# A change to a kernel

A Trainium2 kernel in raw Bass. Each change is traced through the code before it is run; then its result is given, and at the end why.

## The inputs

From the reference program:

~~~python
kernel_name = 'mk_recurrent_d1_jaxref_r8_e8dd9a'
~~~

The reference program's inputs, by name, type and shape:

~~~text
L0_attn_x: float32 [2, 2048, 128]
L0_attn_time_decay: float32 [16, 1]
L0_attn_time_first: float32 [16, 1]
L0_attn_time_mix: float32 [1, 1, 128]
L0_attn_Wk: float32 [128, 128]
L0_attn_Wv: float32 [128, 128]
L0_attn_Wr: float32 [128, 128]
L0_attn_Wo: float32 [128, 128]
L0_ffn_Wg: float32 [128, 8]
L0_ffn_bg: float32 [8]
L0_ffn_W1: float32 [8, 128, 512]
L0_ffn_b1: float32 [8, 512]
L0_ffn_W2: float32 [8, 512, 128]
L0_ffn_b2: float32 [8, 128]
~~~

## The kernel

This version passes the check below. Parts that the changes do not touch are left out, as marked.

~~~python
from contextlib import ExitStack
import concourse.bass as bass
from concourse import mybir
F32 = mybir.dt.float32
BF16 = mybir.dt.bfloat16
F16 = mybir.dt.float16
I32 = mybir.dt.int32
ALU = mybir.AluOpType
ACT = mybir.ActivationFunctionType
AX = mybir.AxisListType
P = 128
BATCH, T = 2, 2048
TOK = BATCH * T
NT = TOK // P
BLK = 512
TPB = BLK // P
NB = TOK // BLK
NBB = NB // BATCH
HEADS = 16
HEAD = P // HEADS
E = 8
HID = 512
HC = HID // P
RING = 8
SLOTS = NT + E - 1
TURNS = -(-SLOTS // RING)
NS = TURNS * RING
PROJECT_AFTER = 6
PROJECT_EVERY = 4
SPARE = NS * P
XLOADS = 8
STAT = 6
LN_EPS = 1e-5
# ... lines 34 to 42 stand in the diff
    def __init__(self, eng, sem):
        self.eng, self.sem, self.n = eng, sem, 0
    def link(self, ins, meanwhile=None):
        ins.then_inc(self.sem, 1)
        self.n = self.n + 1
        if meanwhile:
            meanwhile()
        self.eng.wait_ge(self.sem, self.n)
def mixture_kernel(nc, x, time_decay, time_first, time_mix, Wk, Wv, Wr, Wo, Wg, bg, W1, b1, W2, b2, out):
    ctx = ExitStack()
    with ctx:
        def sb(name, shape, dt=F32):
            return ctx.enter_context(nc.sbuf_tensor(name, shape, dt))
        def bank(name):
            return ctx.enter_context(nc.psum_tensor(name, [P, BLK], F32))
        def sem(name):
            return ctx.enter_context(nc.semaphore(name))
        xn_rows = nc.dram_tensor("xn_rows", [TOK, P], F32).ap()
        g_rows = nc.dram_tensor("g_rows", [TOK + SPARE, P], F32).ap()
        x_sb = sb("x_sb", [P, NT, P])
        xn_sb = sb("xn_sb", [P, NT, P])
        s_sb = xn_sb
        xnT = sb("xnT", [P, BATCH, T + 1])
        xmT = sb("xmT", [P, TOK])
        kef = xmT
        kT = sb("kT", [P, TOK])
        vT = sb("vT", [P, TOK])
        rT = sb("rT", [P, TOK])
        g_sb = kT[:, :].rearrange("p (n d) -> p n d", d=P)
        w1 = sb("w1", [P, E, HID])
# ... lines 73 to 80 stand in the diff
        bias_rows = sb("bias_rows", [BK, 2, P], BF16)
        same_row = sb("same_row", [P, BQ], BF16)
        pick2 = sb("pick2", [BK, E, P], BF16)
        tmix = sb("tmix", [P, 1])
        omt = sb("omt", [P, 1])
# ... lines 86 to 92 left out
        ytab = sb("ytab", [P, TAYLOR])
        ser = sb("ser", [P, 1])
        a_exp = sb("a_exp", [P, 1])
# ... lines 96 to 103 stand in the diff
        mdif = sb("mdif", [P, NT])
        var = sb("var", [P, NT])
        std = sb("std", [P, NT])
# ... lines 107 to 142 stand in the diff
        sidx = sb("sidx", [P, NS], I32)
        ecmp = sb("ecmp", [P, NS, E])
        esum = sb("esum", [P, NS])
        etab = sb("etab", [P, NS], I32)
        xg = [sb(f"xg{j}", [P, P]) for j in range(RING)]
        xgT = [sb(f"xgT{j}", [P, P]) for j in range(2)]
        w1e = [sb(f"w1e{j}", [P, HID]) for j in range(2)]
        gout = [sb(f"gout{j}", [P, P]) for j in range(RING)]
        z = sb("z", [P, 2, BLK + 1])
# ... lines 152 to 164 stand in the diff
        ld_w1 = sem("ld_w1")
        ld_w2 = sem("ld_w2")
        ld_dec = sem("ld_dec")
# ... lines 168 to 171 left out
        consts = sem("consts")
# ... lines 173 to 178 left out
        omt_ready = sem("omt_ready")
        wT_ps = sem("wT_ps")
        wT_ready = sem("wT_ready")
        var_ready = sem("var_ready")
        std_ready = sem("std_ready")
# ... lines 184 to 201 stand in the diff
        experts_ready = sem("experts_ready")
        kvr_ps = sem("kvr_ps")
        kvr_out = sem("kvr_out")
# ... lines 205 to 213 left out
        k_capped = sem("k_capped")
        kef_ready = sem("kef_ready")
        k_ready = sem("k_ready")
        rw_ready = sem("rw_ready")
        s_ps = sem("s_ps")
        s_ready = sem("s_ready")
        g_loaded = [sem(f"g_loaded{c}") for c in range(NB)]
# ... lines 221 to 228 stand in the diff
        g_v = g_rows[0:TOK, :].rearrange("(n p) d -> p n d", p=P)
        HALF = NT // 2
        block = ctx.enter_context(nc.Block())
        @block.sync
        def _(sp):
            for j in range(XLOADS):
                tiles = slice(j * NT // XLOADS, (j + 1) * NT // XLOADS)
                sp.dma_start(x_sb[:, tiles, :], x_v[:, tiles, :]).then_inc(ld_x[j], 16)
# ... lines 237 to 254 stand in the diff
                sp.wait_ge(scattered[j], 16 * len(range(j, SLOTS, RING)))
            sp.wait_ge(rw_ready, NB)
            for c in range(NB):
                tiles = slice(c * TPB, (c + 1) * TPB)
                sp.dma_start(g_sb[:, tiles, :], g_v[:, tiles, :]).then_inc(g_loaded[c], 16)
            for c in range(NB):
                sp.wait_ge(out_dve, c + 1)
                sp.dma_start(out_v[:, c * TPB:(c + 1) * TPB, :],
                             g_sb[:, c * TPB:(c + 1) * TPB, :]).then_inc(stored, 16)
            sp.wait_ge(stored, 16 * NB)
        @block.gpsimd
        def _(pool):
            g = nc.gpsimd
            step = Steps(pool, pool_step)
            g.memset(ones[:, :], 1.0).then_inc(ones_ready, 1)
            step.link(g.memset(ident[:, :], 0.0))
            g.affine_select(out=ident[:, :], in_=ident[:, :], compare_op=ALU.not_equal, fill=1.0, base=0,
                            pattern=[[-1, P]], channel_multiplier=1).then_inc(consts, 1)
            step.link(g.memset(same_row[:, :], 0.0))
            for m in range(0, P, BQ):
                ins = g.affine_select(out=same_row[:, :], in_=same_row[:, :], compare_op=ALU.not_equal, fill=1.0,
                                      base=-m, pattern=[[-1, BQ]], channel_multiplier=1)
# ... lines 277 to 286 stand in the diff
            g.memset(going[:, :, 0], 0.0).then_inc(consts, 1)
            g.memset(one8[:, :], 1.0).then_inc(consts, 1)
            g.memset(xnT[:, :, 0], 0.0).then_inc(consts, 1)
            for n in range(1, TAYLOR + 1):
                last = g.memset(minus_over_n[:, n - 1:n], -1.0 / n)
# ... lines 292 to 308 stand in the diff
            step.link(g.tensor_scalar(ytab[:, :], minus_over_n[:, :], ydec[:, 0:1], None, ALU.mult))
            g.tensor_scalar(large[:, :], small[:, :], -1.0, 1.0, ALU.mult, ALU.add)
            step.link(g.tensor_scalar(ser[:, :], ytab[:, TAYLOR - 1:TAYLOR], 1.0, None, ALU.add))
            for n in range(TAYLOR - 1, 0, -1):
                step.link(g.tensor_scalar(ser[:, :], ser[:, :], ytab[:, n - 1:n], 1.0, ALU.mult, ALU.add))
            g.tensor_tensor(ser[:, :], ser[:, :], small[:, :], ALU.mult)
            step.link(g.tensor_tensor(a_exp[:, :], a_exp[:, :], large[:, :], ALU.mult))
            g.tensor_tensor(a[:, :], a_exp[:, :], ser[:, :], ALU.add).then_inc(decay_ready, 1)
            for k in range(NB):
                if k % NBB == 0:
                    pool.wait_ge(ln_ready, k // NBB + 1)
                for j in range(2):
                    n = k * TPB + j
                    last = g.tensor_scalar(xn_sb[:, n, :], x_sb[:, n, :], rstd[:, n:n + 1], nbias[:, n:n + 1],
                                           ALU.mult, ALU.add)
                last.then_inc(xn_pool, 1)
# ... lines 325 to 328 left out
            step.link(g.tensor_tensor(bias_r[:, 1, :, :], bias_r[:, 0, :, :], bias_part[:, 1, :, :], ALU.subtract))
            step.link(g.tensor_copy(bias_part[:, 2, :, :], bias_r[:, 1, :, :]))
            for j in range(3):
                rows = slice(j * BQ, (j + 1) * BQ)
                ins = g.tensor_copy(bias_rows[rows, :, :], bias_part[rows, j, :, :])
            step.link(ins)
# ... lines 335 to 353 stand in the diff
                    pool.wait_ge(xgT_ps, s - RING + 1)
                g.indirect_dma_start(xg[j][:, :], None, xn_rows,
                                     bass.IndirectOffsetOnAxis(gidx[:, s:s + 1], 0)).then_inc(gathered[j], 16)
# ... lines 357 to 361 left out
            pool.wait_ge(gidx_ready, 1)
            pool.wait_ge(xn_stored, 16 * BATCH)
# ... lines 364 to 374 left out
        def _(dve):
            v = nc.vector
            step = Steps(dve, dve_step)
            with_stats, normalised = [0], [0]
            def stats_tile():
# ... lines 380 to 383 left out
                return v.bn_stats(stats[:, n, :], x_sb[:, n, :])
            def finish_stats(h, go_on):
                t = slice(h * HALF, (h + 1) * HALF)
                v.tensor_tensor(msum[:, t], stats[:, t, 1], stats[:, t, 4], ALU.add)
                step.link(v.tensor_tensor(mdif[:, t], stats[:, t, 1], stats[:, t, 4], ALU.subtract))
# ... lines 389 to 411 stand in the diff
                v.tensor_scalar(xn_sb[:, n, :], x_sb[:, n, :], rstd[:, n:n + 1], nbias[:, n:n + 1],
                                ALU.mult, ALU.add).then_inc(xn_dve, 1)
            def normalise_first_half():
                if normalised[0] < len(own_tiles) // 2:
                    normalise_tile()
            def mix_shifted(k):
                dve.wait_ge(mixed_a, k + 1)
                b, c = divmod(k, NBB)
                if c:
                    dve.wait_ge(xnT_ready, k + 1)
                v.scalar_tensor_tensor(out=xmT[:, k * BLK:(k + 1) * BLK], in0=xnT[:, b, c * BLK:(c + 1) * BLK],
                                       scalar=omt[:, 0:1], in1=xmT[:, k * BLK:(k + 1) * BLK],
                                       op0=ALU.mult, op1=ALU.add).then_inc(xm_ready, 1)
            while with_stats[0] < HALF:
                last = stats_tile()
            step.link(last)
            finish_stats(0, go_on=stats_tile)
            for _ in range(len(own_tiles) // 4):
                normalise_tile()
            while with_stats[0] < NT:
# ... lines 432 to 504 stand in the diff
                decay = a[:, 0:1].to_broadcast([P, BLK])
                n0 = step.n
# ... lines 507 to 513 stand in the diff
                                     ALU.mult, ALU.add).then_inc(dve_step, 1)
                dve.wait_ge(dve_step, n0 + KV)
                v.tensor_tensor_scan(zkv[:, 1:BLK + 1], decay, vT[:, here], zkv[:, 0:1],
                                     ALU.mult, ALU.add).then_inc(dve_step, 1)
                dve.wait_ge(dve_step, n0 + SCAN_K)
                dve.wait_ge(kef_ready, q + 1)
                v.tensor_tensor(den[:, :], kef[:, here], zk[:, 0:BLK], ALU.add).then_inc(dve_step, 1)
                dve.wait_ge(dve_step, n0 + SCAN_KV)
                v.scalar_tensor_tensor(out=num[:, :], in0=vT[:, here], scalar=ef[:, 0:1],
                                       in1=zkv[:, 0:BLK], op0=ALU.mult, op1=ALU.add).then_inc(dve_step, 1)
# ... lines 524 to 530 stand in the diff
                if q >= 2:
                    dve.wait_ge(s_ps, q - 1)
                v.tensor_tensor(rw[q % 2][:, half_a], signum[:, half_a], rden[:, half_a], ALU.mult)
                dve.wait_ge(dve_step, n0 + RDEN_B)
                v.tensor_tensor(rw[q % 2][:, half_b], signum[:, half_b], rden[:, half_b],
                                ALU.mult).then_inc(rw_ready, 1)
                step.n = n0 + RDEN_B
            dve.wait_ge(decay_ready, 1)
            for q in range(NB):
                if q % NBB == 0:
                    dve.wait_ge(k_ready, q // NBB + 1)
                attend(q)
            dve.wait_ge(s_ready, NB)
            for c in range(NB + 1):
                if c < NB:
                    cols = slice(c * TPB, (c + 1) * TPB)
                    dve.wait_ge(g_loaded[c], 16)
                    v.tensor_tensor(g_sb[:, cols, :], g_sb[:, cols, :], s_sb[:, cols, :],
                                    ALU.mult).then_inc(prod_ready, 1)
                if c:
                    cols = slice((c - 1) * TPB, c * TPB)
                    dve.wait_ge(prod_ready, c)
                    v.tensor_tensor(g_sb[:, cols, :], g_sb[:, cols, :], x_sb[:, cols, :],
                                    ALU.add).then_inc(out_dve, 1)
        @block.scalar
        def _(act):
            s = nc.scalar
            act.dma_start(tdec[:, :], time_decay.to_broadcast([HEADS, HEAD])).then_inc(ld_dec, 16)
# ... lines 559 to 599 stand in the diff
                act.wait_ge(act_step, 2)
                s.activation(kef[:, here], kT[:, here], ACT.Copy, bias=K_EPS, scale=ef[:, 0:1]
                             ).then_inc(kef_ready, 1)
            def copy_w1(n):
                e = act.value_load(etab[0:1, n:n + 1], min_val=0, max_val=E - 1)
                s.copy(w1e[n % 2][:, :], w1[:, bass.ds(e, 1), :].rearrange("p o h -> p (o h)")).then_inc(w1e_in, 1)
            def copy_xgT(n):
                act.wait_ge(xgT_ps, n + 1)
                s.copy(xgT[n % 2][:, :], psXg[n % 2][:, 0:P]).then_inc(layer1_in, 1)
# ... lines 609 to 624 left out
            act.wait_ge(kvr_ps, 3 * NB)
# ... lines 626 to 628 left out
            act.wait_ge(xn_stored, 16 * BATCH)
# ... lines 630 to 644 left out
        def _(pe):
            t = nc.tensor
            pe.wait_ge(ones_ready, 1)
# ... lines 648 to 704 stand in the diff
            def layer1(n, e):
                t.matmul(psH[n % 2][:, :], bias_rows[:, 0, :],
                         same_row[0:BK, bass.ds(e * HC, HC)].unsqueeze(2).to_broadcast([BK, HC, P]),
# ... lines 708 to 710 left out
                for c in range(HC):
                    cols = slice(c * P, (c + 1) * P)
                    last = t.matmul(psH[n % 2][:, cols], w1e[n % 2][:, cols], xgT[n % 2][:, :],
                                    start=False, stop=c == HC - 1)
                last.then_inc(hid_ps, 1)
            def layer2(n, e):
# ... lines 717 to 721 left out
                for c in range(HC):
                    cols = slice(c * P, (c + 1) * P)
                    last = t.matmul(psYe[n % 2][:, 0:P], hidT[n % 2][:, cols],
                                    w2[:, bass.ds(e * HC + c, 1), :].rearrange("p o d -> p (o d)"),
                                    start=False, stop=c == HC - 1)
                last.then_inc(y_ps, 1)
            def project(q):
# ... lines 729 to 731 left out
                for j in range(TPB):
                    last = t.matmul(psS[:, j * P:(j + 1) * P], rw[q % 2][:, j * P:(j + 1) * P], wT[:, 3, :],
                                    start=True, stop=True)
                last.then_inc(s_ps, 1)
# ... lines 736 to 741 left out
            pe.wait_ge(kvr_out, 3 * NB)
# ... lines 743 to 774 left out
~~~

## The check

Each version is built for the chip and then run in the instruction-level simulator with its race detector on. The run must end, and the outputs must be finite and agree with the reference within bounds. A version can fail by a data race, a semaphore race, a deadlock, NaN or inf, wrong values, a read of memory that it has not written, or a refusal by the build. The simulator fills memory that was never written with NaN and refuses most reads of bytes that still belong to an earlier tile.

## Change 1, to the kernel above

~~~diff
--- before.py
+++ after.py
@@ -34,9 +34,10 @@
 K_EPS = 1e-16
 K_CLAMP = 60.0
 WARM_UP = 36
-POOL_TILES = 5
 TAYLOR = 9
 SMALL_DECAY = 0.5
+ROUND = 12582912.0
+HALF_STEP = 127.0 / 256.0
 BQ = E * HC
 BK = 3 * BQ
 class Steps:
@@ -73,8 +74,11 @@
         w2 = sb("w2", [P, E * HC, P])
         wnat = sb("wnat", [P, 4, P])
         wT = sb("wT", [P, 4, P])
+        wTk = sb("wTk", [P, 2, P])
         wg = sb("wg", [P, E])
-        bgb = sb("bgb", [P, E])
+        wgpad = sb("wgpad", [P, TPB, P + 32])
+        bgp = sb("bgp", [P, 1])
+        lgT = sb("lgT", [P, BATCH, BLK])
         bias_nat = sb("bias_nat", [BK, 2, P])
         bias_r = sb("bias_r", [BK, 2, 2, P])
         bias_part = sb("bias_part", [BK, 3, 2, P], BF16)
@@ -96,8 +100,10 @@
         a = sb("a", [P, 1])
         ef = sb("ef", [P, 1])
         ident = sb("ident", [P, P])
-        upper = sb("upper", [P, P], BF16)
+        before_q = sb("before_q", [P, P], BF16)
         ones = sb("ones", [P, P], BF16)
+        ones_q = sb("ones_q", [P, P], BF16)
+        eps = sb("eps", [P, 1])
         keep = sb("keep", [P, NB])
         stats = sb("stats", [P, NT, STAT])
         msum = sb("msum", [P, NT])
@@ -107,36 +113,34 @@
         rstd = sb("rstd", [P, NT])
         newt = sb("newt", [P, NT])
         nbias = sb("nbias", [P, NT])
-        logit = sb("logit", [P, NT, E])
         lmax = sb("lmax", [P, NT])
         first = sb("first", [P, E])
-        wsel = sb("wsel", [P, NT, E])
+        wsel = sb("wsel", [P, BATCH, NT // 2, E])
         wmax = sb("wmax", [P, NT])
-        oh = sb("oh", [P, E, NT], BF16)
-        going = sb("going", [P, E, NT])
-        tot = sb("tot", [P, E, NT])
-        incl = sb("incl", [P, E, NT])
-        excl = sb("excl", [P, E, NT])
-        cnt_i = sb("cnt_i", [P, 2, E], I32)
+        oh = sb("oh", [P, BATCH, E, NT // 2], BF16)
+        cum = sb("cum", [P, BATCH, E, NT // 2], BF16)
+        going = sb("going", [P, E, NT // 2])
+        rsel = sb("rsel", [P, BATCH, E, NT // 2])
+        rank = sb("rank", [P, NT])
+        hi_up = sb("hi_up", [P, NT])
+        lo_h = sb("lo_h", [P, NT], F16)
+        tiles_up = sb("tiles_up", [P, E])
         tiles_f = sb("tiles_f", [P, E])
         one8 = sb("one8", [P, E])
         end_t = sb("end_t", [P, E])
-        base_s = sb("base_s", [P, E])
-        posw = sb("posw", [P, E, NT])
-        pos = sb("pos", [P, NT])
-        pos_i = sb("pos_i", [P, 3, NT], I32)
-        hi_f = sb("hi_f", [P, NT])
-        lo_f = sb("lo_f", [P, NT])
+        base_t = sb("base_t", [P, E])
+        bsel = sb("bsel", [P, BATCH, E, NT // 2])
+        base_n = sb("base_n", [P, NT])
+        hi_h = sb("hi_h", [P, NT], F16)
         iota_s = sb("iota_s", [P, NS])
         padrow = sb("padrow", [P, NS])
-        iota_h = sb("iota_h", [P, P], F16)
+        iota_f = sb("iota_f", [P, P])
+        iota_q = sb("iota_q", [P, P], F16)
         tokc = sb("tokc", [P, NT])
         ohlo = sb("ohlo", [P, NT, P], F16)
         ohhi_hidif = sb("ohhi_hidif", [P, 2, NT, NS], F16)
-        ohhi, hidif = ohhi_hidif[:, 0, :, :], ohhi_hidif[:, 1, :, :]
-        inv = sb("inv", [P, NS])
+        ohhi, is_hi = ohhi_hidif[:, 0, :, :], ohhi_hidif[:, 1, :, :]
         upper_half = sb("upper_half", [P, NS])
-        presence = sb("presence", [P, NS])
         gidx_f = sb("gidx_f", [P, NS])
         pad_f = sb("pad_f", [P, 2, NS])
         gidx = sb("gidx", [P, NS], I32)
@@ -152,13 +156,17 @@
         zk, zkv = z[:, 0, :], z[:, 1, :]
         ohhi_f = ohhi_hidif[:, :, :, :].rearrange("p a n s -> p (a n s)").bitcast(F32)
         hidT = [ohhi_f[:, m * HID:(m + 1) * HID] for m in range(2)]
-        rw = [sb(f"rw{m}", [P, BLK]) for m in range(2)]
+        xnT_f = xnT[:, :, :].rearrange("p b t -> p (b t)")
+        rw = [xnT_f[:, m * BLK:(m + 1) * BLK] for m in range(2)]
         ohlo_f = ohlo[:, :, :].rearrange("p n s -> p (n s)").bitcast(F32)
         den, rden, num, signum = (ohlo_f[:, m * BLK:(m + 1) * BLK] for m in range(4))
         psX, psH0, psH1, psT0, psT1, psY, psS, psG = [bank(f"ps{i}") for i in range(8)]
         psH, psT = [psH0, psH1], [psT0, psT1]
         psXg, psYe = [psX, psT0], [psY, psT1]
-        psK = [psH0, psH1, psY]
+        psK = [psY, psH0, psH1]
+        psL = [psH0, psH1]
+        psB = [psG, psS]
+        psR, psW = psX, psY
         ld_x = [sem(f"ld_x{j}") for j in range(XLOADS)]
         ld_proj = sem("ld_proj")
         ld_small = sem("ld_small")
@@ -184,18 +192,21 @@
         ln_ready = sem("ln_ready")
         xn_pool = sem("xn_pool")
         xn_dve = sem("xn_dve")
+        xn_act = sem("xn_act")
         xn_stored = sem("xn_stored")
         xnT_ps = sem("xnT_ps")
         xnT_ready = sem("xnT_ready")
         mixed_a = sem("mixed_a")
         xm_ready = sem("xm_ready")
+        wg_ready = sem("wg_ready")
+        ld_bg = sem("ld_bg")
+        logits_ps = sem("logits_ps")
+        lg_ready = sem("lg_ready")
+        wTk_ready = sem("wTk_ready")
         gates = sem("gates")
         oh_ready = sem("oh_ready")
-        prefix_ready = sem("prefix_ready")
-        slots_ready = sem("slots_ready")
+        rank_ps = sem("rank_ps")
         onehots = sem("onehots")
-        onehots_pool = sem("onehots_pool")
-        hidif_ready = sem("hidif_ready")
         inv_ps = sem("inv_ps")
         gidx_ready = sem("gidx_ready")
         idx_ready = sem("idx_ready")
@@ -221,8 +232,11 @@
         prod_ready = sem("prod_ready")
         out_dve = sem("out_dve")
         stored = sem("stored")
-        NCONST_TOKC = 11
-        NCONST = 14
+        NCONST = 15
+        DOUBLED = range(NBB, NB)
+        KVR = ([(0, c) for c in range(NBB)] + [(1, c) for c in range(NBB)] + [(0, c) for c in DOUBLED] +
+               [(1, c) for c in range(NBB, NB)] + [(2, c) for c in range(NB)])
+        AFTER_KVR = {pair: m + 1 for m, pair in enumerate(KVR)}
         x_v = x.rearrange("b (n p) d -> p (b n) d", p=P)
         out_v = out.rearrange("b (n p) d -> p (b n) d", p=P)
         xn_v = xn_rows.rearrange("(n p) d -> p n d", p=P)
@@ -237,18 +251,21 @@
             for t, w in enumerate((Wk, Wv, Wr, Wo)):
                 sp.dma_start(wnat[:, t, :], w).then_inc(ld_proj, 16)
             sp.wait_ge(bias_clear, 1)
+            for j in range(TPB):
+                sp.dma_start(bgp[j * 32:j * 32 + E, :], bg.rearrange("(e o) -> e o", o=1)).then_inc(ld_bg, 16)
             for j in range(3):
                 sp.dma_start(bias_nat[j * BQ:(j + 1) * BQ, 0, :],
                              b1.rearrange("e (c h) -> (e c) h", h=P)).then_inc(ld_bias, 16)
                 sp.dma_start(bias_nat[j * BQ:j * BQ + E, 1, :], b2).then_inc(ld_bias, 16)
-            sp.wait_ge(ld_small, 16 * 3)
+            sp.wait_ge(ld_small, 16 * 2)
             sp.wait_ge(ld_proj, 16 * 4)
             sp.wait_ge(ld_bias, 16 * 6)
             sp.dma_start(w1[:, :, :], W1.rearrange("e d h -> d e h")).then_inc(ld_w1, 16)
             sp.dma_start(w2[:, :, :], W2.rearrange("e (c p) d -> p (e c) d", p=P)).then_inc(ld_w2, 16)
             for b in range(BATCH):
                 sp.wait_ge(xn_pool, NBB * (b + 1))
-                sp.wait_ge(xn_dve, 2 * NBB * (b + 1))
+                sp.wait_ge(xn_dve, NBB * (b + 1))
+                sp.wait_ge(xn_act, NBB * (b + 1))
                 sp.dma_start(xn_v[:, b * HALF:(b + 1) * HALF, :],
                              xn_sb[:, b * HALF:(b + 1) * HALF, :]).then_inc(xn_stored, 16)
             for j in range(RING):
@@ -277,10 +294,14 @@
                 if m + BQ < P:
                     step.link(ins)
             ins.then_inc(same_row_ready, 1)
+            g.memset(bgp[:, :], 0.0)
             g.memset(bias_nat[:, 1, :], 0.0).then_inc(bias_clear, 1)
-            step.link(g.memset(upper[:, :], 1.0))
-            g.affine_select(out=upper[:, :], in_=upper[:, :], compare_op=ALU.is_gt, fill=0.0, base=0,
+            step.link(g.memset(wgpad[:, :, :], 0.0))
+            step.link(g.memset(before_q[:, :], 0.0))
+            g.affine_select(out=before_q[:, :], in_=before_q[:, :], compare_op=ALU.is_gt, fill=-1.0 / P, base=0,
                             pattern=[[1, P]], channel_multiplier=-1).then_inc(consts, 1)
+            g.memset(ones_q[:, :], 1.0 / P).then_inc(consts, 1)
+            g.memset(eps[:, :], LN_EPS).then_inc(consts, 1)
             step.link(g.memset(keep[:, :], 1.0))
             g.memset(keep[:, :].rearrange("p (b k) -> p b k", b=BATCH)[:, :, 0], 0.0).then_inc(consts, 1)
             step.link(g.memset(going[:, :, :], 1.0))
@@ -292,17 +313,19 @@
             last.then_inc(consts, 1)
             g.iota(first[:, :], pattern=[[-1, E]], base=E, channel_multiplier=0,
                    allow_small_or_imprecise_dtypes=True).then_inc(consts, 1)
-            g.iota(iota_h[:, :], pattern=[[1, P]], base=0, channel_multiplier=0,
-                   allow_small_or_imprecise_dtypes=True).then_inc(consts, 1)
+            step.link(g.iota(iota_f[:, :], pattern=[[1, P]], base=0, channel_multiplier=0,
+                             allow_small_or_imprecise_dtypes=True))
+            g.tensor_scalar(iota_q[:, :], iota_f[:, :], -1.0 / P, None, ALU.mult).then_inc(consts, 1)
             g.iota(iota_s[:, :], pattern=[[1, NS]], base=0, channel_multiplier=0,
                    allow_small_or_imprecise_dtypes=True).then_inc(consts, 1)
-            g.iota(tokc[:, :], pattern=[[P, NT]], base=-TOK // 2, channel_multiplier=1,
-                   allow_small_or_imprecise_dtypes=True).then_inc(consts, 1)
-            pool.wait_ge(consts, NCONST_TOKC)
+            step.link(g.iota(tokc[:, :], pattern=[[P, NT]], base=-TOK // 2, channel_multiplier=1,
+                             allow_small_or_imprecise_dtypes=True))
             g.tensor_scalar(tokc[:, NT // 2:], tokc[:, NT // 2:], 1.0, None, ALU.add).then_inc(consts, 1)
-            g.iota(padrow[:, :], pattern=[[P, NS]], base=TOK, channel_multiplier=1,
+            g.iota(padrow[:, :], pattern=[[P, NS]], base=TOK // 2, channel_multiplier=1,
                    allow_small_or_imprecise_dtypes=True).then_inc(consts, 1)
             g.memset(z[:, :, :], 0.0).then_inc(consts, 1)
+            pool.wait_ge(ld_small, 16 * 2)
+            g.tensor_copy(wgpad[:, :, 0:E], wg[:, :].unsqueeze(1).to_broadcast([P, TPB, E])).then_inc(wg_ready, 1)
             pool.wait_ge(dec_ready, 1)
             step.link(g.tensor_scalar(ydec[:, :], dec[:, :], SMALL_DECAY, None, ALU.min))
             g.tensor_scalar(small[:, :], dec[:, :], SMALL_DECAY, None, ALU.is_le)
@@ -335,19 +358,6 @@
             g.tensor_tensor(pick2[:, :, :], bias_rows[:, 1, :].unsqueeze(1).to_broadcast([BK, E, P]),
                             same_row[0:BK, 0:E].unsqueeze(2).to_broadcast([BK, E, P]), ALU.mult
                             ).then_inc(bias_ready, 1)
-            def cap_keys(b):
-                here = slice(b * T, (b + 1) * T)
-                pool.wait_ge(kvr_out, (b + 1) * NBB)
-                g.tensor_scalar(kT[:, here], kT[:, here], K_CLAMP, None, ALU.min).then_inc(k_capped, 1)
-            cap_keys(0)
-            pool.wait_ge(slots_ready, 1)
-            g.tensor_tensor(hidif[:, :, :], iota_s[:, :].unsqueeze(1).to_broadcast([P, NT, NS]),
-                            hi_f[:, :].unsqueeze(2).to_broadcast([P, NT, NS]), ALU.subtract
-                            ).then_inc(hidif_ready, 1)
-            cap_keys(1)
-            for n in range(NT - POOL_TILES, NT):
-                last = g.tensor_scalar(ohlo[:, n, :], iota_h[:, :], lo_f[:, n:n + 1], None, ALU.is_equal)
-            last.then_inc(onehots_pool, 1)
             def gather(s):
                 j = s % RING
                 if s >= RING:
@@ -389,23 +399,23 @@
                 v.tensor_tensor(var[:, t], stats[:, t, 2], stats[:, t, 5], ALU.add)
                 step.link(v.scalar_tensor_tensor(out=newt[:, t], in0=mdif[:, t], scalar=0.25, in1=mdif[:, t],
                                                  op0=ALU.mult, op1=ALU.mult), go_on)
-                step.link(v.scalar_tensor_tensor(out=var[:, t], in0=var[:, t], scalar=1.0 / P, in1=newt[:, t],
-                                                 op0=ALU.mult, op1=ALU.add), go_on)
-                v.tensor_scalar(var[:, t], var[:, t], LN_EPS, None, ALU.add).then_inc(var_ready, 1)
+                v.scalar_tensor_tensor(out=var[:, t], in0=var[:, t], scalar=1.0 / P, in1=newt[:, t],
+                                       op0=ALU.mult, op1=ALU.add).then_inc(var_ready, 1)
                 go_on()
                 go_on()
                 dve.wait_ge(var_ready, h + 1)
                 dve.wait_ge(std_ready, h + 1)
                 step.link(v.reciprocal(rstd[:, t], std[:, t]), go_on)
                 step.link(v.tensor_tensor(newt[:, t], rstd[:, t], rstd[:, t], ALU.mult), go_on)
-                step.link(v.tensor_tensor(newt[:, t], newt[:, t], var[:, t], ALU.mult), go_on)
+                step.link(v.scalar_tensor_tensor(out=newt[:, t], in0=var[:, t], scalar=LN_EPS, in1=newt[:, t],
+                                                 op0=ALU.add, op1=ALU.mult), go_on)
                 step.link(v.tensor_scalar(newt[:, t], newt[:, t], -0.5, 1.5, ALU.mult, ALU.add), go_on)
                 step.link(v.tensor_tensor(rstd[:, t], rstd[:, t], newt[:, t], ALU.mult), go_on)
                 v.scalar_tensor_tensor(out=nbias[:, t], in0=msum[:, t], scalar=-0.5, in1=rstd[:, t],
                                        op0=ALU.mult, op1=ALU.mult).then_inc(ln_ready, 1)
                 go_on()
                 dve.wait_ge(ln_ready, h + 1)
-            own_tiles = [n for n in range(NT) if n % TPB >= 2]
+            own_tiles = [n for n in range(NT) if n % TPB == 3]
             def normalise_tile():
                 n = own_tiles[normalised[0]]
                 normalised[0] += 1
@@ -432,73 +442,90 @@
                 last = stats_tile()
             step.link(last)
             finish_stats(1, go_on=normalise_first_half)
-            dve.wait_ge(ld_small, 16 * 3)
+            while normalised[0] < len(own_tiles):
+                normalise_tile()
+            dve.wait_ge(ld_small, 16 * 2)
             v.tensor_scalar(omt[:, :], tmix[:, :], -1.0, 1.0, ALU.mult, ALU.add).then_inc(omt_ready, 1)
-            for k in range(NB // 2, NB):
-                normalise_tile()
-                normalise_tile()
-                if k == NB // 2:
-                    dve.wait_ge(omt_ready, 1)
-                mix_shifted(k - NB // 2)
-            for k in range(NB // 2, NB):
-                mix_shifted(k)
-            dve.wait_ge(gates, NB)
-            gate_ps = psG[:, 0:NT * E].rearrange("p (n e) -> p n e", e=E)
-            step.link(v.tensor_tensor(logit[:, :, :], gate_ps, bgb[:, :].unsqueeze(1).to_broadcast([P, NT, E]),
-                                      ALU.add))
-            step.link(v.tensor_reduce(lmax[:, :], logit[:, :, :], AX.X, ALU.max))
-            step.link(v.tensor_tensor(wsel[:, :, :], logit[:, :, :],
-                                      lmax[:, :].unsqueeze(2).to_broadcast([P, NT, E]), ALU.is_equal))
-            step.link(v.tensor_tensor(wsel[:, :, :], wsel[:, :, :],
-                                      first[:, :].unsqueeze(1).to_broadcast([P, NT, E]), ALU.mult))
-            step.link(v.tensor_reduce(wmax[:, :], wsel[:, :, :], AX.X, ALU.max))
-            ins = v.tensor_tensor(oh[:, :, :].rearrange("p e n -> p n e"), wsel[:, :, :],
-                                  wmax[:, :].unsqueeze(2).to_broadcast([P, NT, E]), ALU.is_equal)
-            ins.then_inc(oh_ready, 1)
-            dve.wait_ge(oh_ready, 1)
-            dve.wait_ge(prefix_ready, 1)
-            EN = E * NT
-            flat = lambda t: t[:, :, :].rearrange("p e n -> p (e n)")
-            step.link(v.tensor_copy(flat(tot), psS[:, EN:2 * EN]))
-            step.link(v.tensor_tensor_scan(flat(incl), flat(going), flat(tot), 0.0, ALU.mult, ALU.add))
-            v.tensor_tensor(flat(excl), flat(incl), flat(tot), ALU.subtract)
-            step.link(v.tensor_scalar(cnt_i[:, 0, :], incl[:, :, NT - 1], float(P - 1), None, ALU.add))
-            step.link(v.tensor_scalar(cnt_i[:, 1, :], cnt_i[:, 0, :], 7, None, ALU.logical_shift_right))
-            step.link(v.tensor_copy(tiles_f[:, :], cnt_i[:, 1, :]))
+            HN = NT // 2
+            def pick_experts(h):
+                t = slice(h * HN, (h + 1) * HN)
+                logit = psB[h][:, :].rearrange("p (i j c) -> p j i c", i=TPB, j=NBB)[:, :, :, 0:E]
+                grid = lambda a: a.rearrange("p (j i) -> p j i", i=TPB).unsqueeze(3).to_broadcast([P, NBB, TPB, E])
+                dve.wait_ge(gates, h + 1)
+                step.link(v.tensor_reduce(lmax[:, t].rearrange("p (j i) -> p j i", i=TPB), logit, AX.X, ALU.max))
+                step.link(v.tensor_tensor(wsel[:, h, :, :].rearrange("p (j i) e -> p j i e", i=TPB), logit,
+                                          grid(lmax[:, t]), ALU.is_equal))
+                step.link(v.tensor_tensor(wsel[:, h, :, :], wsel[:, h, :, :],
+                                          first[:, :].unsqueeze(1).to_broadcast([P, HN, E]), ALU.mult))
+                step.link(v.tensor_reduce(wmax[:, t], wsel[:, h, :, :], AX.X, ALU.max))
+                step.link(v.tensor_tensor(oh[:, h, :, :].rearrange("p e n -> p n e"), wsel[:, h, :, :],
+                                          wmax[:, t].unsqueeze(2).to_broadcast([P, HN, E]), ALU.is_equal))
+                v.tensor_tensor_scan(cum[:, h, :, :].rearrange("p e n -> p (e n)"),
+                                     going[:, :, :].rearrange("p e n -> p (e n)"),
+                                     oh[:, h, :, :].rearrange("p e n -> p (e n)"), 0.0,
+                                     ALU.mult, ALU.add).then_inc(oh_ready, 1)
+            def place_rows(h):
+                t = slice(h * HN, (h + 1) * HN)
+                dve.wait_ge(rank_ps, h + 1)
+                step.link(v.tensor_tensor(rsel[:, h, :, :],
+                                          psR[:, h * E * HN:(h + 1) * E * HN].rearrange("p (e n) -> p e n", e=E),
+                                          oh[:, h, :, :], ALU.mult))
+                step.link(v.tensor_reduce(rank[:, t], rsel[:, h, :, :].rearrange("p e n -> p n e"), AX.X, ALU.add))
+                step.link(v.tensor_scalar(hi_up[:, t], rank[:, t], -HALF_STEP, ROUND, ALU.add, ALU.add))
+                step.link(v.scalar_tensor_tensor(out=lo_h[:, t], in0=hi_up[:, t], scalar=ROUND, in1=rank[:, t],
+                                                 op0=ALU.subtract, op1=ALU.subtract))
+            def rows_onehot(h):
+                t = slice(h * HN, (h + 1) * HN)
+                return v.tensor_tensor(ohlo[:, t, :], iota_q[:, :].unsqueeze(1).to_broadcast([P, HN, P]),
+                                       lo_h[:, t].unsqueeze(2).to_broadcast([P, HN, P]), ALU.is_equal)
+            pick_experts(0)
+            dve.wait_ge(omt_ready, 1)
+            mix_shifted(0)
+            mix_shifted(1)
+            place_rows(0)
+            rows_onehot(0)
+            mix_shifted(2)
+            pick_experts(1)
+            mix_shifted(3)
+            place_rows(1)
+            step.link(v.tensor_scalar(tiles_up[:, :], psR[:, NT * E:NT * E + E], HALF_STEP, ROUND, ALU.add, ALU.add))
+            step.link(v.tensor_scalar(tiles_f[:, :], tiles_up[:, :], ROUND, None, ALU.subtract))
             step.link(v.tensor_tensor_scan(end_t[:, :], one8[:, :], tiles_f[:, :], 0.0, ALU.mult, ALU.add))
-            step.link(v.tensor_tensor(base_s[:, :], end_t[:, :], tiles_f[:, :], ALU.subtract))
-            step.link(v.tensor_scalar(base_s[:, :], base_s[:, :], float(P), None, ALU.mult))
-            step.link(v.tensor_tensor(flat(posw), psS[:, 0:EN], flat(excl), ALU.add))
-            step.link(v.tensor_tensor(posw[:, :, :], posw[:, :, :],
-                                      base_s[:, :].unsqueeze(2).to_broadcast([P, E, NT]), ALU.add))
-            step.link(v.tensor_tensor(posw[:, :, :], posw[:, :, :], oh[:, :, :], ALU.mult))
-            step.link(v.tensor_reduce(pos[:, :], posw[:, :, :].rearrange("p e n -> p n e"), AX.X, ALU.add))
-            step.link(v.tensor_copy(pos_i[:, 0, :], pos[:, :]))
-            v.tensor_scalar(pos_i[:, 1, :], pos_i[:, 0, :], 7, None, ALU.logical_shift_right)
-            step.link(v.tensor_scalar(pos_i[:, 2, :], pos_i[:, 0, :], P - 1, None, ALU.bitwise_and))
-            v.tensor_copy(hi_f[:, :], pos_i[:, 1, :])
-            v.tensor_copy(lo_f[:, :], pos_i[:, 2, :]).then_inc(slots_ready, 1)
-            dve.wait_ge(slots_ready, 1)
-            for n in range(NT - POOL_TILES):
-                v.tensor_scalar(ohlo[:, n, :], iota_h[:, :], lo_f[:, n:n + 1], None, ALU.is_equal)
-            dve.wait_ge(hidif_ready, 1)
-            v.scalar_tensor_tensor(out=ohhi[:, :, :], in0=hidif[:, :, :], scalar=0.0,
-                                   in1=tokc[:, :].unsqueeze(2).to_broadcast([P, NT, NS]),
-                                   op0=ALU.is_equal, op1=ALU.mult).then_inc(onehots, 1)
+            step.link(v.tensor_tensor(base_t[:, :], end_t[:, :], tiles_f[:, :], ALU.subtract))
+            step.link(v.tensor_tensor(bsel[:, :, :, :], oh[:, :, :, :],
+                                      base_t[:, :].unsqueeze(1).unsqueeze(3).to_broadcast([P, BATCH, E, HN]), ALU.mult))
+            step.link(v.tensor_reduce(base_n[:, :].rearrange("p (h n) -> p h n", h=BATCH),
+                                      bsel[:, :, :, :].rearrange("p h e n -> p h n e"), AX.X, ALU.add))
+            step.link(v.scalar_tensor_tensor(out=hi_h[:, :], in0=hi_up[:, :], scalar=ROUND, in1=base_n[:, :],
+                                             op0=ALU.subtract, op1=ALU.add))
+            step.link(v.tensor_tensor(is_hi[:, :, :], iota_s[:, :].unsqueeze(1).to_broadcast([P, NT, NS]),
+                                      hi_h[:, :].unsqueeze(2).to_broadcast([P, NT, NS]), ALU.is_equal))
+            v.tensor_tensor(ohhi[:, :, :], is_hi[:, :, :], tokc[:, :].unsqueeze(2).to_broadcast([P, NT, NS]), ALU.mult)
+            rows_onehot(1).then_inc(onehots, 1)
             step.link(v.tensor_tensor(ecmp[:, :, :], iota_s[:, :].unsqueeze(2).to_broadcast([P, NS, E]),
                                       end_t[:, :].unsqueeze(1).to_broadcast([P, NS, E]), ALU.is_ge))
             step.link(v.tensor_reduce(esum[:, :], ecmp[:, :, :], AX.X, ALU.add))
             v.tensor_scalar(etab[:, :], esum[:, :], float(E - 1), None, ALU.min).then_inc(experts_ready, 1)
             dve.wait_ge(inv_ps, 1)
-            step.link(v.tensor_copy(inv[:, :], psG[:, 0:NS]))
-            v.tensor_scalar(upper_half[:, :], inv[:, :], 0.0, None, ALU.is_gt)
-            v.tensor_scalar(pad_f[:, 0, :], inv[:, :], 0.0, None, ALU.is_equal)
-            step.link(v.tensor_scalar(presence[:, :], inv[:, :], 0.0, float(TOK // 2), ALU.not_equal, ALU.mult))
-            step.link(v.tensor_tensor(gidx_f[:, :], inv[:, :], upper_half[:, :], ALU.subtract))
-            step.link(v.tensor_tensor(gidx_f[:, :], gidx_f[:, :], presence[:, :], ALU.add))
-            v.tensor_copy(gidx[:, :], gidx_f[:, :]).then_inc(gidx_ready, 1)
+            inv = psG[:, 0:NS]
+            step.link(v.tensor_scalar(upper_half[:, :], inv, 0.0, None, ALU.is_gt))
+            v.scalar_tensor_tensor(out=gidx[:, :], in0=inv, scalar=float(TOK // 2), in1=upper_half[:, :],
+                                   op0=ALU.add, op1=ALU.subtract).then_inc(gidx_ready, 1)
+            v.tensor_scalar(pad_f[:, 0, :], inv, 0.0, None, ALU.is_equal)
+            step.link(v.scalar_tensor_tensor(out=gidx_f[:, :], in0=inv, scalar=float(TOK // 2), in1=upper_half[:, :],
+                                             op0=ALU.add, op1=ALU.subtract))
             step.link(v.tensor_tensor(pad_f[:, 1, :], padrow[:, :], pad_f[:, 0, :], ALU.mult))
             v.tensor_tensor(sidx[:, :], pad_f[:, 1, :], gidx_f[:, :], ALU.add).then_inc(idx_ready, 1)
+            def cap_keys(b):
+                here = slice(b * T, (b + 1) * T)
+                dve.wait_ge(kvr_out, AFTER_KVR[0, (b + 1) * NBB - 1])
+                v.tensor_scalar(kT[:, here], kT[:, here], K_CLAMP, None, ALU.min).then_inc(k_capped, 1)
+            mix_shifted(4)
+            mix_shifted(5)
+            cap_keys(0)
+            mix_shifted(6)
+            mix_shifted(7)
+            cap_keys(1)
             def attend(q):
                 here = slice(q * BLK, (q + 1) * BLK)
                 half_a, half_b = slice(0, BLK // 2), slice(BLK // 2, BLK)
@@ -507,7 +534,7 @@
                 CARRY, KV, SCAN_K, SCAN_KV, DEN, NUM, RDEN_A, SIGNUM, RDEN_B = range(1, 10)
                 v.tensor_scalar(z[:, :, 0:1], z[:, :, BLK:BLK + 1], keep[:, q:q + 1], None,
                                 ALU.mult).then_inc(dve_step, 1)
-                dve.wait_ge(kvr_out, NB + q + 1)
+                dve.wait_ge(kvr_out, AFTER_KVR[1, q])
                 v.tensor_tensor(vT[:, here], kT[:, here], vT[:, here], ALU.mult).then_inc(dve_step, 1)
                 dve.wait_ge(dve_step, n0 + CARRY)
                 v.tensor_tensor_scan(zk[:, 1:BLK + 1], decay, kT[:, here], zk[:, 0:1],
@@ -524,7 +551,7 @@
                 dve.wait_ge(dve_step, n0 + DEN)
                 v.reciprocal(rden[:, half_a], den[:, half_a]).then_inc(dve_step, 1)
                 dve.wait_ge(dve_step, n0 + NUM)
-                dve.wait_ge(kvr_out, 2 * NB + q + 1)
+                dve.wait_ge(kvr_out, AFTER_KVR[2, q])
                 v.tensor_tensor(signum[:, :], num[:, :], rT[:, here], ALU.mult).then_inc(dve_step, 1)
                 v.reciprocal(rden[:, half_b], den[:, half_b]).then_inc(dve_step, 1)
                 dve.wait_ge(dve_step, n0 + SIGNUM)
@@ -559,41 +586,77 @@
             act.dma_start(tfir[:, :], time_first.to_broadcast([HEADS, HEAD])).then_inc(ld_dec, 16)
             act.dma_start(tmix[:, :], time_mix.rearrange("a b d -> d (a b)")).then_inc(ld_small, 16)
             act.dma_start(wg[:, :], Wg).then_inc(ld_small, 16)
-            act.dma_start(bgb[:, :], bg.rearrange("(o e) -> o e", o=1).to_broadcast([P, E])).then_inc(ld_small, 16)
             def deviation(h):
                 t = slice(h * HALF, (h + 1) * HALF)
                 act.wait_ge(var_ready, h + 1)
-                s.activation(std[:, t], var[:, t], ACT.Sqrt).then_inc(std_ready, 1)
+                s.activation(std[:, t], var[:, t], ACT.Sqrt, bias=eps[:, 0:1]).then_inc(std_ready, 1)
             act.wait_ge(ld_dec, 16 * 2)
             s.activation(dec[:, :], tdec[:, :], ACT.Exp).then_inc(act_step, 1)
             s.activation(ef[:, :], tfir[:, :], ACT.Exp).then_inc(act_step, 1)
             act.wait_ge(act_step, 1)
             s.activation(a_exp[:, :], dec[:, :], ACT.Exp, scale=-1.0).then_inc(dec_ready, 1)
-            deviation(0)
-            act.wait_ge(ld_small, 16 * 3)
-            for k in range(NB):
+            def normalise(k):
+                n = k * TPB + 2
+                act.wait_ge(ln_ready, k // NBB + 1)
+                s.activation(xn_sb[:, n, :], x_sb[:, n, :], ACT.Identity, bias=nbias[:, n:n + 1],
+                             scale=rstd[:, n:n + 1]).then_inc(xn_act, 1)
+            def copy_xnT(k):
                 b, c = divmod(k, NBB)
                 act.wait_ge(xnT_ps, k + 1)
                 s.copy(xnT[:, b, 1 + c * BLK:1 + (c + 1) * BLK], psT[k % 2][:, :]).then_inc(xnT_ready, 1)
-                s.mul(xmT[:, k * BLK:(k + 1) * BLK], psT[k % 2][:, :], tmix[:, 0:1]).then_inc(mixed_a, 1)
-                if k == 1:
-                    deviation(1)
-                if k == 3:
-                    act.wait_ge(wT_ps, 1)
-                    s.copy(wT[:, :, :].rearrange("p t d -> p (t d)"), psX[:, :]).then_inc(wT_ready, 1)
-            for m in range(3 * NB):
-                t, c = divmod(m, NB)
+            def mix_here(k):
+                b, c = divmod(k, NBB)
+                act.wait_ge(xnT_ready, k + 1)
+                s.mul(xmT[:, k * BLK:(k + 1) * BLK], xnT[:, b, 1 + c * BLK:1 + (c + 1) * BLK],
+                      tmix[:, 0:1]).then_inc(mixed_a, 1)
+            def copy_logits(h):
+                act.wait_ge(logits_ps, h + 1)
+                s.activation(lgT[:, h, :], psL[h][:, :], ACT.Identity, bias=bgp[:, 0:1]).then_inc(lg_ready, 1)
+            act.wait_ge(consts, NCONST)
+            deviation(0)
+            for k in range(NBB):
+                normalise(k)
+            copy_xnT(0)
+            copy_xnT(1)
+            deviation(1)
+            copy_xnT(2)
+            copy_xnT(3)
+            for k in range(NBB, NB):
+                normalise(k)
+            act.wait_ge(ld_bg, 16 * TPB)
+            copy_logits(0)
+            copy_xnT(4)
+            copy_xnT(5)
+            act.wait_ge(ld_small, 16 * 2)
+            mix_here(0)
+            copy_xnT(6)
+            mix_here(1)
+            copy_xnT(7)
+            mix_here(2)
+            copy_logits(1)
+            mix_here(3)
+            act.wait_ge(wT_ps, 1)
+            s.copy(wT[:, :, :].rearrange("p t d -> p (t d)"), psW[:, :]).then_inc(wT_ready, 1)
+            s.mul(wTk[:, 0, :], psW[:, 0:P], tmix[:, 0:1])
+            act.wait_ge(omt_ready, 1)
+            s.mul(wTk[:, 1, :], psW[:, 0:P], omt[:, 0:1]).then_inc(wTk_ready, 1)
+            def exp_keys(b):
+                half = slice(b * T, (b + 1) * T)
+                act.wait_ge(k_capped, b + 1)
+                s.activation(kT[:, half], kT[:, half], ACT.Exp).then_inc(k_ready, 1)
+            for m, (t, c) in enumerate(KVR):
                 here = slice(c * BLK, (c + 1) * BLK)
                 act.wait_ge(kvr_ps, m + 1)
                 if t < 2:
                     s.copy((kT, vT)[t][:, here], psK[m % 3][:, :]).then_inc(kvr_out, 1)
                 else:
                     s.activation(rT[:, here], psK[m % 3][:, :], ACT.Sigmoid).then_inc(kvr_out, 1)
-                if m == 2 * NB - 1:
-                    for b in range(BATCH):
-                        half = slice(b * T, (b + 1) * T)
-                        act.wait_ge(k_capped, b + 1)
-                        s.activation(kT[:, half], kT[:, half], ACT.Exp).then_inc(k_ready, 1)
+                if m < NBB:
+                    mix_here(NBB + m)
+                if (t, c) == (1, NBB + 1):
+                    exp_keys(0)
+                if (t, c) == (1, NB - 1):
+                    exp_keys(1)
             def scale_k(q):
                 here = slice(q * BLK, (q + 1) * BLK)
                 act.wait_ge(k_ready, q // NBB + 1)
@@ -648,57 +711,95 @@
             for m in range(WARM_UP):
                 t.matmul(psS[:, :], ones[:, :], ones[:, 0:1].to_broadcast([P, BLK]), start=True, stop=True)
             pe.wait_ge(consts, NCONST)
-            def logits(k):
-                b, c = divmod(k, NBB)
-                pe.wait_ge(xnT_ready, k + 1)
-                for j in range(TPB):
-                    n = k * TPB + j
-                    c0 = 1 + c * BLK + j * P
-                    last = t.matmul(psG[:, n * E:(n + 1) * E], xnT[:, b, c0:c0 + P], wg[:, :],
-                                    start=True, stop=True)
-                last.then_inc(gates, 1)
-            for k in range(NB):
+            def transposes(k):
                 pe.wait_ge(xn_pool, k + 1)
-                pe.wait_ge(xn_dve, 2 * (k + 1))
+                pe.wait_ge(xn_act, k + 1)
+                pe.wait_ge(xn_dve, k + 1)
                 if k >= 2:
-                    pe.wait_ge(mixed_a, k - 1)
+                    pe.wait_ge(xnT_ready, k - 1)
                 for j in range(TPB):
                     last = t.transpose(psT[k % 2][:, j * P:(j + 1) * P], xn_sb[:, k * TPB + j, :], ident[:, :])
                 last.then_inc(xnT_ps, 1)
-                if k == 1:
-                    pe.wait_ge(ld_small, 16 * 3)
-                if k == 2:
-                    pe.wait_ge(ld_proj, 16 * 4)
-                    for m in range(4):
-                        last = t.transpose(psX[:, m * P:(m + 1) * P], wnat[:, m, :], ident[:, :])
-                    last.then_inc(wT_ps, 1)
-                if k:
-                    logits(k - 1)
-            logits(NB - 1)
+            def logits(k):
+                h, j = divmod(k, NBB)
+                if k == 0:
+                    pe.wait_ge(wg_ready, 1)
+                pe.wait_ge(xnT_ready, k + 1)
+                last = t.matmul(psL[h][:, :], wgpad[:, :, :].rearrange("p j c -> p (j c)")[:, j * P:(j + 1) * P],
+                                xnT[:, h, 1 + j * BLK:1 + (j + 1) * BLK], start=j == 0, stop=j == NBB - 1)
+                if j == NBB - 1:
+                    last.then_inc(logits_ps, 1)
+            def logits_by_token(h):
+                pe.wait_ge(lg_ready, h + 1)
+                for i in range(TPB):
+                    last = t.transpose(psB[h][:, i * P:(i + 1) * P], lgT[:, h, i * P:(i + 1) * P], ident[:, :])
+                last.then_inc(gates, 1)
+            def ranks(h):
+                EN = E * NT // 2
+                flat = lambda a: a[:, h, :, :].rearrange("p e n -> p (e n)")
+                here = psR[:, h * EN:(h + 1) * EN]
+                total = lambda b: cum[:, b, :, NT // 2 - 1]
+                pe.wait_ge(oh_ready, h + 1)
+                t.matmul(here, ones_q[:, :], flat(cum), start=True, stop=False)
+                last = t.matmul(here, before_q[:, :], flat(oh), start=False, stop=h == 0)
+                if h:
+                    t.matmul(here, ones_q[:, :], total(0).unsqueeze(2).to_broadcast([P, E, NT // 2]),
+                             start=False, stop=True)
+                    t.matmul(psR[:, 2 * EN:2 * EN + E], ones_q[:, :], total(0), start=True, stop=False)
+                    last = t.matmul(psR[:, 2 * EN:2 * EN + E], ones_q[:, :], total(1), start=False, stop=True)
+                last.then_inc(rank_ps, 1)
+            def kvr(m):
+                w, c = KVR[m]
+                if m >= 3:
+                    pe.wait_ge(kvr_out, m - 2)
+                if w == 0 and c in DOUBLED:
+                    b, j = divmod(c, NBB)
+                    pe.wait_ge(xnT_ready, c + 1)
+                    t.matmul(psK[m % 3][:, :], wTk[:, 0, :], xnT[:, b, 1 + j * BLK:1 + (j + 1) * BLK],
+                             start=True, stop=False)
+                    last = t.matmul(psK[m % 3][:, :], wTk[:, 1, :], xnT[:, b, j * BLK:(j + 1) * BLK],
+                                    start=False, stop=True)
+                else:
+                    pe.wait_ge(xm_ready, c + 1)
+                    last = t.matmul(psK[m % 3][:, :], wT[:, w, :], xmT[:, c * BLK:(c + 1) * BLK],
+                                    start=True, stop=True)
+                last.then_inc(kvr_ps, 1)
+            transposes(0)
+            transposes(1)
+            logits(0)
+            transposes(2)
+            logits(1)
+            transposes(3)
+            logits(2)
+            logits(3)
+            pe.wait_ge(ld_proj, 16 * 4)
+            for m in range(4):
+                last = t.transpose(psW[:, m * P:(m + 1) * P], wnat[:, m, :], ident[:, :])
+            last.then_inc(wT_ps, 1)
+            transposes(4)
+            logits_by_token(0)
+            transposes(5)
+            logits(4)
+            ranks(0)
+            transposes(6)
+            logits(5)
+            transposes(7)
+            logits(6)
+            logits(7)
+            logits_by_token(1)
             pe.wait_ge(wT_ready, 1)
-            def kvr(first, end):
-                for m in range(first, end):
-                    w, c = divmod(m, NB)
-                    pe.wait_ge(xm_ready, c + 1)
-                    if m >= 3:
-                        pe.wait_ge(kvr_out, m - 2)
-                    t.matmul(psK[m % 3][:, :], wT[:, w, :], xmT[:, c * BLK:(c + 1) * BLK],
-                             start=True, stop=True).then_inc(kvr_ps, 1)
-            def prefix():
-                pe.wait_ge(oh_ready, 1)
-                EN = E * NT
-                ohf = oh[:, :, :].rearrange("p e n -> p (e n)")
-                t.matmul(psS[:, 0:EN], upper[:, :], ohf, start=True, stop=True)
-                t.matmul(psS[:, EN:2 * EN], ones[:, :], ohf, start=True, stop=True).then_inc(prefix_ready, 1)
-            kvr(0, 2)
-            prefix()
-            kvr(2, 2 * NB)
+            pe.wait_ge(wTk_ready, 1)
+            for m in range(3):
+                kvr(m)
+            ranks(1)
+            for m in range(3, 10):
+                kvr(m)
             pe.wait_ge(onehots, 1)
-            pe.wait_ge(onehots_pool, 1)
             for n in range(NT):
                 last = t.matmul(psG[:, 0:NS], ohlo[:, n, :], ohhi[:, n, :], start=(n == 0), stop=(n == NT - 1))
             last.then_inc(inv_ps, 1)
-            kvr(2 * NB, 3 * NB)
+            for m in range(10, len(KVR)):
+                kvr(m)
             def transpose_rows(n):
                 pe.wait_ge(gathered[n % RING], 16 * (n // RING + 1))
                 t.transpose(psXg[n % 2][:, 0:P], xg[n % RING][:, :], ident[:, :]).then_inc(xgT_ps, 1)
~~~

### Trace

1. Hunks in order. Constants: POOL_TILES goes, ROUND and HALF_STEP come. Buffers: wTk, wgpad, bgp, lgT, before_q, ones_q, eps, cum, rsel, bsel and others come; logit, tot, incl, excl, posw, inv go. Aliases: rw moves onto xnT; psK is reordered; psL, psB, psR, psW come. Semaphores: xn_act, wg_ready, ld_bg, logits_ps, lg_ready, wTk_ready and rank_ps come; prefix_ready, slots_ready, onehots_pool and hidif_ready go. NCONST becomes 15, and KVR and AFTER_KVR appear. SP: bg loads, ld_small 32, xn counts. Pool: new constants, wgpad; key capping and one-hots leave. DVE: epsilon folding, own_tiles, a rewritten router, cap_keys. ACT: normalise, split mixing, logits copies, exp_keys. PE: transposes, logits, ranks, kvr order.

2. Constants count. Increments on `consts`: ident, before_q, ones_q, eps, keep, going, one8, xnT column 0, minus_over_n, first, iota_q, iota_s, tokc, padrow, z. That is 15, equal to NCONST. The removed `pool.wait_ge(consts, NCONST_TOKC)` protected the tokc add, which is now protected by `step.link(g.iota(tokc...`. DVE reads first, going and one8 after gates, which PE posts after its own consts wait.

3. Space. In bytes per partition: x_sb, xn_sb, xnT, four T-wide buffers, w1 and w2 give 147464; wnat, wT, wTk 5120; wg, wgpad, bgp, lgT 6692; bias group 7232; scalars about 120; ident to stats 2084; LN vectors and lmax, first 1056; router 6624; ohlo and ohhi_hidif 13312; index tables 2560; xg, xgT, w1e, gout 13312; z 4104. The sum is about 209680 against about 208 KiB. Net growth over the passing version is about 650 bytes, since rw gives back 4096. Some 3.1 KB stays for padding, so it fits.

4. Bias load. Is the bgp memset done when SP writes bgp? `g.memset(bgp...)` precedes the bias_nat memset that posts bias_clear. Each Pool core runs its instructions in order and an instruction completes only when all eight cores finish, so the later completion covers the earlier. Four loads post 64; ACT waits `16 * TPB`. All 128 partitions have been zeroed.

5. Logits geometry. Flattened wgpad holds wg at columns 0, 160, 320, 480. Slice j starts at 128j, so wg lands at 0, 32, 64, 96 in the slices, and no other copy falls inside (j=2 covers 256 to 383, holding only 320). Block j's logits sit on partitions 32j to 32j+7 and the others receive zero; bgp matches at `j * 32`. Only j=0 has start=True, and transposes between go to psT0/psT1, other banks. After transposition psB column is i*128+32j+e; `(i j c) -> p j i c` gives tile 4j+i. This agrees with n.

6. Ranks. before_q is 0 where f>p and -1/128 where f<=p. Thus the matmul subtracts own-tile rows p>=f from the inclusive count, leaving the exclusive rank over 128. The scan restarts per expert because going[:, :, 0] is 0; values to 16 are exact in bf16. For h=1 total(0) is added. In psR, `here` for h=1 is columns 128 to 255, and the totals at 256 to 263 start only after that group's last matmul. start=True clears bits, not data, so half 0 survives. Can PE write psX while DVE reads it? ranks(1) waits oh_ready 2, posted after place_rows(0)'s linked PSUM read. Closed.

7. Rounding. (2r-127)/256 has an odd numerator, so no ties: r=0 gives 0, r=127 gives 0.496 to 0, r=128 gives 0.504 to 1. lo_h is -(r mod 128)/128, exact in fp16 and matching iota_q. Tiles: count 0 gives 0, 1 gives 1, 128 gives 1, 129 gives 2: the ceiling. hi_h is at most 39. tokc runs -2048 to -1 and 1 to 2048, exact in fp16.

8. Slot table. For inv=0, gidx is 2048, a legal row of xn_rows. sidx is 2048 plus padrow from 2048, hence 4096 upward to 9215, the last spare row. Real tokens: -2048 gives 0, 2048 gives 4095. The DVE instructions here take at most one PSUM tensor input each, and their patterns need at most three free dimensions.

9. LayerNorm shares. Pool takes j=0,1, ACT j=2, DVE j=3: eight own tiles; two, then two in the second finish, then four after ln_ready 2. SP waits 4 and 8 on both xn_dve and xn_act; PE waits k+1. The activation adds eps, and the Newton step uses `(var + LN_EPS) * newt`, so the two agree.

10. Deadlock. PE reaches logits(3) after copies 0 to 3; ACT's copy_logits(0) follows normalise(4..7). transposes(4) needs xn_act 5 and xnT_ready 3: met. ACT then copies 4, 5, mixes block 0, and copy_xnT(6) waits on PE past ranks(0), which needs oh_ready 1. DVE posts that in pick_experts(0) before any mix_shifted. mix_shifted(1) needs mix_here(1), after copy 6: free by then. pick_experts(1) needs copy_logits(1), which follows mix_here(2); no DVE result blocks it. ranks(1) follows kvr(0..2), needing xm_ready 3 and wTk_ready; mix_shifted(2) is past.

11. The later half. PE stalls on onehots after kvr(9); kvr(8) and kvr(9) use xnT, not xm_ready, so DVE is free to be in the router. Then inv_ps frees DVE to mix 4 and 5. ACT's mix_here(4..7) occur at m=0..3. exp_keys(0) at m=13 needs cap_keys(0), after mix_shifted(5) and count 4; kvr(13) needs xm_ready 6. cap_keys(1) waits 12. ACT has passed m=11 before any exp. No cycle appears.

12. Doubled keys. wTk rows are scaled by tmix and omt on the contraction partition, and the two matmuls take current and shifted xnT. psY: ACT's last read of psW posts wTk_ready, awaited before kvr(0). psH0 and psH1 are drained by copy_logits, covered by lg_ready waits before kvr(1), kvr(2).

13. rw on xnT. rw occupies columns 0 to 1023 of batch 0. Readers: PE logits(0), logits(1), ACT mix_here(0), mix_here(1), DVE mixes. Could attend(0) overwrite a live read? `dve.wait_ge(mixed_a, k + 1)` orders ACT; gates orders PE; doubled kvr reads only batch 1, columns from 2049. No overlap.

14. Other aliases. den and the rest lie on ohlo, read by PE before inv_ps, which DVE awaits. kef on xmT is written by scale_k; the printed `act.wait_ge(kvr_ps, 3 * NB)` is there, though the call site is left out. psK's last banks go to layer1 and layer2; `pe.wait_ge(kvr_out, 3 * NB)` covers all three, its neighbours being left out.

15. Weighing. Nothing traced ends in a fault. The riskiest new access is the write of rw over xnT, closed by `dve.wait_ge(mixed_a, k + 1)` and the gates wait. Remaining doubt is a builder rule, such as a bf16 scan output, on which the Trainium skill does not say. The forecast is a pass.

Verdict before the run: it passes the check (chance of passing: 83 in 100).

### Result

The version passed the check. It also gave the right result on a Trainium2 chip.

## Why change 1 passed

A near version deadlocked:

~~~text
DeadlockException: Deadlock detected!
simulate(): machine quiescent with 29 timeline(s) still parked — deadlock:
  core 0 I-2076: parked on SemWait { wait: SyncWait { sync_type: semaphore, id: 117, ant_name: Some("consts"), wait_mode: sem_ge_imm, wait_value: Some(17), wait_reg: None }, receive_overhead_ns: 12 }
  core 0 I-217: parked on SemWait { wait: SyncWait { sync_type: semaphore, id: 129, ant_name: Some("ln_ready"), wait_mode: sem_ge_imm, wait_value: Some(1), wait_reg: None }, receive_overhead_ns: 35 }
[cut]
~~~

From that version to this one (the hunks that bear on the fault; 3 others are left out):

~~~diff
--- before.py
+++ after.py
@@ -167,5 +167,5 @@
         psL = [psH0, psH1]
         psB = [psG, psS]
-        psR = psX
+        psR, psW = psX, psY
         ld_x = [sem(f"ld_x{j}") for j in range(XLOADS)]
         ld_proj = sem("ld_proj")
@@ -233,5 +233,5 @@
         out_dve = sem("out_dve")
         stored = sem("stored")
-        NCONST = 17
+        NCONST = 15
         DOUBLED = range(NBB, NB)
         KVR = ([(0, c) for c in range(NBB)] + [(1, c) for c in range(NBB)] + [(0, c) for c in DOUBLED] +
@@ -324,5 +324,5 @@
             g.iota(padrow[:, :], pattern=[[P, NS]], base=TOK // 2, channel_multiplier=1,
                    allow_small_or_imprecise_dtypes=True).then_inc(consts, 1)
-            g.memset(z[:, :, :], 0.0).then_inc(consts, 2)
+            g.memset(z[:, :, :], 0.0).then_inc(consts, 1)
             pool.wait_ge(ld_small, 16 * 2)
             g.tensor_copy(wgpad[:, :, 0:E], wg[:, :].unsqueeze(1).to_broadcast([P, TPB, E])).then_inc(wg_ready, 1)
@@ -782,6 +781,4 @@
             transposes(5)
             logits(4)
-            pe.wait_ge(wT_ready, 1)
-            pe.wait_ge(wTk_ready, 1)
             ranks(0)
             transposes(6)
@@ -791,4 +788,6 @@
             logits(7)
             logits_by_token(1)
+            pe.wait_ge(wT_ready, 1)
+            pe.wait_ge(wTk_ready, 1)
             for m in range(3):
                 kvr(m)
~~~

The easiest break is the count behind `act.wait_ge(consts, NCONST)`, which the change puts before `deviation(0)`. Fifteen Pool instructions increment `consts`, each by 1, and `NCONST = 15`, so the wait is met.

The near version had `NCONST = 17` and ended with `then_inc(consts, 2)` on the `z` memset: 14 + 2 = 16. No instruction supplies a seventeenth. The message shows exactly that: I-2076 parked on `consts` at 17. ACT then likely never posts `std_ready`, DVE never posts `ln_ready`, and I-217, likely on Pool, stays parked at `ln_ready` 1. The rule comes from the code and the message: a `wait_ge` above the sum of all increments never ends.

A second cycle likely lay behind it (not run alone). The near version waited on `wT_ready` and `wTk_ready` before `ranks(0)`. In ACT's order as printed for change 1 (the near version's own ACT lines are not printed), ACT posts those only after `copy_xnT(6)` and `copy_xnT(7)`, which need transposes that PE issues after `ranks(0)`. Here those waits come after `logits_by_token(1)`. That is allowed because `psR, psW = psX, psY` keeps the weight transposes out of the bank that `ranks(0)` writes.

The trace in hindsight. Step 2 decided the case: its list of fifteen increments recounts to 15, equal to `NCONST`, where the near version had 16 against 17. Step 10 traced PE and ACT through `ranks(0)` to `copy_xnT(6)`, the order in which the near version's second cycle likely lay, and step 12 covered the new bank through `wTk_ready` before `kvr(0)`. The byte total of step 3 recounts to 209680, and its net growth to 648.

Step 14 rested partly on left-out lines, the call site of `scale_k` and the neighbours of the `kvr_out` wait. Step 3 called the four `TOK`-wide buffers T-wide, though it counted their bytes right. The pass settles the doubt about a builder rule on the bf16 scan output, and that the space suffices. The chip run also gave the right result.

To carry over. When a change adds or removes initialisers counted by one semaphore, sum every increment, its amount included, against the waited constant. When a wait moves in one engine's order, check that its poster does not need work which the waiting engine issues later.
